# A change to a kernel

A Trainium2 kernel in raw Bass. Each change is traced through the code before it is run; then its result is given, and at the end why.

## The inputs

From the reference program:

~~~python
kernel_name = 'mk_prb_d1_jaxref_r8_8cc22e'
~~~

The reference program's inputs, by name, type and shape:

~~~text
L0_attn_x: float32 [32, 256, 128]
L0_attn_Wq: float32 [128, 128]
L0_attn_Wk: float32 [128, 128]
L0_attn_Wv: float32 [128, 256]
L0_attn_Wg: float32 [128, 256]
L0_attn_Wgk: float32 [128, 4]
L0_attn_bgk: float32 [4]
L0_attn_Wo: float32 [256, 128]
L0_attn_gnorm_w: float32 [64]
L0_ffn_gate_w: float32 [128, 8]
L0_ffn_w1: float32 [8, 128, 512]
L0_ffn_b1: float32 [8, 512]
L0_ffn_w2: float32 [8, 512, 128]
L0_ffn_b2: float32 [8, 128]
~~~

## The kernel

This version passes the check below. Parts that the changes do not touch are left out, as marked.

~~~python
from contextlib import ExitStack
import concourse.bass as bass
from concourse import mybir
ALU = mybir.AluOpType
ACT = mybir.ActivationFunctionType
AX = mybir.AxisListType
F32 = mybir.dt.float32
BF16 = mybir.dt.bfloat16
I32 = mybir.dt.int32
F32R = mybir.dt.float32r
P = 128
# ... lines 12 to 17 stand in the diff
    return not isinstance(i, int) or 0 <= i * 2 + j + d < n
class Chain:
    def __init__(self, eng, sem, per_step):
        self.eng, self.sem, self.per_step = eng, sem, per_step
    def begin(self, step):
        self.base, self.n = step * self.per_step, 0
    def up(self, ins):
        ins.then_inc(self.sem, 1)
        self.n += 1
    def wait(self):
        self.eng.wait_ge(self.sem, self.base + self.n)
    def end(self):
        assert self.n == self.per_step
def build_layer(nc, x, Wq, Wk, Wv, Wg, Wgk, bgk, Wo, gnorm_w, gate_w, w1, b1, w2, b2, out):
    SEQS, SEQ, D = x.shape
    TOKENS = SEQS * SEQ
    TILES = TOKENS // P
    H = Wgk.shape[1]
    DK = Wq.shape[1] // H
    DV = Wv.shape[1] // H
    HV = H * DV
    EXP, _, FF = w1.shape
# ... lines 40 to 43 left out
    GROUPS = TILES // GT
    SUPER = GROUPS // 4
    HT = TILES // 2
    HC = HT * H
    LS = P // GT
    R = 8
    BLOCKS = TILES + EXP - 1
    TURNS = -(-BLOCKS // R)
    TAIL = BLOCKS - (TURNS - 1) * R
    ROWS = TURNS * R
    XW = D + 4
    CLEARS = 12
    BR = ROWS // CLEARS
    WB = FF + FC + D
    TE = TILES * EXP
    TH = TILES * H
    KC = TE // P
    BAND = (2 * KC - 1) * P
    x_t = x.rearrange("s (k p) d -> p (s k) d", p=P)
# ... lines 63 to 69 stand in the diff
            return ctx.enter_context(nc.sbuf_tensor(name, shape, dt))
        def ps(name, shape):
            return ctx.enter_context(nc.psum_tensor(name, shape, F32))
        def sem(name):
            return ctx.enter_context(nc.semaphore(name))
        ident = sb("ident", [P, P])
        centre = sb("centre", [P, P])
        upto = sb("upto", [P, P])
        sixteenth = sb("sixteenth", [P, P])
        neg_half_ident = sb("neg_half_ident", [P, P])
        one_col = sb("one_col", [P, 1])
        before = sb("before", [P, P], BF16)
        onesb = sb("onesb", [P, P], BF16)
        band_i = sb("band_i", [P, BAND], I32)
        band = sb("band", [P, BAND], BF16)
        iota_i = sb("iota_i", [P, P], I32)
        iota_f = sb("iota_f", [P, P])
        ids = sb("ids", [P, TILES], I32)
        rev_i = sb("rev_i", [P, EXP], I32)
# ... lines 89 to 108 left out
        x_all = sb("x_all", [P, TILES, XW])
        stats = sb("stats", [P, TILES, 6])
        msum = sb("msum", [P, TILES])
        mdif = sb("mdif", [P, TILES])
        msq = sb("msq", [P, TILES])
        vpe = sb("vpe", [P, TILES])
        rstd = x_all[:, :, D + 2]
        lg = sb("lg", [P, TILES, NL])
        lmax = sb("lmax", [P, TILES])
        d_all = sb("d_all", [P, TILES, EXP])
        ex = sb("ex", [P, TILES, EXP])
        sumex = sb("sumex", [P, TILES])
        z = sb("z", [P, HT, H])
        az = sb("az", [P, HC])
        ez = sb("ez", [P, HC])
        l1 = sb("l1", [P, HC])
        lnv = sb("lnv", [P, HT, H])
        g_half = sb("g_half", [P, HC])
# ... lines 127 to 133 stand in the diff
        onehot = sb("onehot", [P, TILES, EXP], BF16)
        count = sb("count", [P, KC], BF16)
        count_bc = sb("count_bc", [P, KC, P], BF16)
        tot_i = sb("tot_i", [P, EXP], I32)
        nb_i = sb("nb_i", [P, EXP], I32)
        cb = [sb(f"cb{q}", [P, 2 * EXP]) for q in range(2)]
        base = sb("base", [P, EXP])
        slot_f = sb("slot_f", [P, TILES, EXP])
        pos = sb("pos", [P, TILES])
        pos_i = sb("pos_i", [P, TILES], I32)
        blank = sb("blank", [P, BR, XW])
        isge = sb("isge", [P, BLOCKS, EXP - 1])
        be_f = sb("be_f", [P, BLOCKS])
        be = sb("be", [P, BLOCKS], I32)
        x_hi = [sb(f"x_hi{j}", [P, SEQ], F32R) for j in range(2)]
        x_lo = [sb(f"x_lo{j}", [P, SEQ], F32R) for j in range(2)]
        gcB = [sb(f"gcB{j}", [P, 2 * H, P]) for j in range(2)]
        E = [sb(f"E{j}", [P, 2, H * P]) for j in range(2)]
# ... lines 152 to 169 left out
        sidx = [sb(f"sidx{j}", [P, 1], I32) for j in range(R)]
        xg = [sb(f"xg{j}", [P, XW]) for j in range(R)]
        xgn = [sb(f"xgn{j}", [P, D]) for j in range(4)]
        xgT = [sb(f"xgT{j}", [P, P]) for j in range(2)]
        wbuf = [t[:].rearrange("p k n -> p (k n)")[:, 0:WB] for t in (gcB[0], gcB[1], E[0], E[1])]
        hid = [t[:].rearrange("p k (c n) -> p (k c) n", n=P) for t in (v_sb[0], th)]
        yb = [sb(f"yb{j}", [P, D]) for j in range(2)]
        yw = [sb(f"yw{j}", [P, D]) for j in range(R)]
        psQK = ps("psQK", [P, 512])
        psVG = ps("psVG", [P, 2, 512])
        psKS = ps("psKS", [P, 512])
        psA = ps("psA", [P, 2, 512])
        psO = ps("psO", [P, 512])
        psT = ps("psT", [P, 512])
        ps_terms = [psKS[:, 0:2 * HC], psT[:, P:P + 2 * HC]]
        lgT = [t[:].rearrange("p k n -> p (k n)") for t in (og, on)]
        x_loaded = [sem(f"x_loaded{g}") for g in range(GROUPS)]
        wr_loaded = sem("wr_loaded")
# ... lines 188 to 194 stand in the diff
        res_stored = [sem(f"res_stored{j}") for j in range(2)]
        xg_loaded = [sem(f"xg_loaded{j}") for j in range(R)]
        scattered = [sem(f"scattered{j}") for j in range(R)]
        pool_consts = sem("pool_consts")
        dve_stats = sem("dve_stats")
        rstd_ready = sem("rstd_ready")
        xt_ps_ready = sem("xt_ps_ready")
        xT_copied = sem("xT_copied")
        wr_centred = sem("wr_centred")
        wr_padded = sem("wr_padded")
        w_centred = sem("w_centred")
        w_hi_ready = sem("w_hi_ready")
        lgT_ps_ready = sem("lgT_ps_ready")
        lgT_copied = sem("lgT_copied")
        lg_ps_ready = sem("lg_ps_ready")
        lg_copied = sem("lg_copied")
        b1_ps_ready = sem("b1_ps_ready")
        b1_copied = sem("b1_copied")
        dve_route = sem("dve_route")
        act_decay = sem("act_decay")
# ... lines 215 to 225 left out
        dve_late = sem("dve_late")
        wo_scaled = sem("wo_scaled")
        sort_cleared = sem("sort_cleared")
# ... lines 229 to 232 left out
        qk_ready = sem("qk_ready")
# ... lines 234 to 240 left out
        oT_ps_ready = sem("oT_ps_ready")
        wo_ready = sem("wo_ready")
# ... lines 243 to 246 left out
        e_ready = sem("e_ready")
# ... lines 248 to 256 left out
        e_masked = sem("e_masked")
# ... lines 258 to 268 left out
        STATS_N = HT + 5
        DECAY_N = 6
        W_LOADS = 1 + EXP * (1 + FC)
        MS_N, Y_N = 2, 2
        LAST = SEQS - 1
        block = ctx.enter_context(nc.Block())
        @block.sync
        def _(sp):
            def load_x(g):
                sp.dma_start(x_all[:, g * GT:(g + 1) * GT, 0:D], x_t[:, g * GT:(g + 1) * GT, :]).then_inc(x_loaded[g], 16)
            for g in range(GROUPS - GT):
                load_x(g)
            sp.dma_start(bgk_bc[:], bgk.partition_broadcast(P)).then_inc(small_loaded, 16)
            for a in range(2):
                sp.dma_start(gn_col[a * DV:(a + 1) * DV, :], gnorm_w.rearrange("(d a) -> d a", a=1)).then_inc(small_loaded, 16)
            sp.dma_start(b1_rows[:], b1.rearrange("e (c f) -> (e c) f", f=P)).then_inc(small_loaded, 16)
            sp.dma_start(wo_raw[:], Wo.rearrange("(a p) d -> p a d", p=P)).then_inc(small_loaded, 16)
            for g in range(GROUPS - GT, GROUPS):
                load_x(g)
# ... lines 288 to 306 stand in the diff
            def store_res(i, j):
# ... lines 308 to 318 stand in the diff
                    sp.wait_ge(qe_ready, s + 1)
                    load_eq(i + 1, j)
                if inside(i, j, -3, SEQS):
                    store_res(*turn(i, j, -3, 2))
# ... lines 323 to 340 stand in the diff
                    clear(4 + j * 4 + k)
                step(2, j)
            with sp.Fori(3, 3 + EXP // 2) as i:
                for j in range(2):
                    step(i, j)
                    e = bass.ds((i - 3) * 2 + j, 1)
                    sp.dma_start(w1b[:, e, 0:FF], w1[e, :, :].rearrange("e d f -> d e f")).then_inc(w_loaded, 16)
            with sp.Fori(3 + EXP // 2, SEQS // 4 + 1) as i:
                for j in range(2):
                    step(i, j)
            sp.wait_ge(hi_ready, EXP * FC * D // SEQ)
            sp.wait_ge(lo_ready, EXP * FC * D // SEQ)
            with sp.Fori(SEQS // 4 + 1, SEQS // 4 + 1 + EXP // 2) as i:
                for j in range(2):
                    step(i, j)
                    e = bass.ds((i - SEQS // 4 - 1) * 2 + j, 1)
                    for c in range(FC):
                        sp.dma_start(w2_sb[:, e, c, :], w2[e, c * P:(c + 1) * P, :].rearrange("e f d -> f e d")).then_inc(w_loaded, 16)
            with sp.Fori(SEQS // 4 + 1 + EXP // 2, SEQS // 2 - 1) as i:
                for j in range(2):
                    step(i, j)
            def load_block(i, j):
                b = i * R + j
                if not (isinstance(i, int) and i == 0):
                    sp.wait_ge(dve_y, (b - R + 1) * Y_N)
                sp.dma_start(xg[j][:], sorted_dram[bass.ds(b * P, P), :]).then_inc(xg_loaded[j], 16)
            sp.wait_ge(placed, TILES * 16)
            for j in range(R):
                load_block(0, j)
            for s in range(SEQS - 2, SEQS + 1):
                step(s // 2, s % 2)
            for s in range(SEQS - 2, SEQS):
                store_res(s // 2, s % 2)
            with sp.Fori(1, TURNS - 1) as i:
                for j in range(R):
                    load_block(i, j)
            for j in range(TAIL):
                load_block(TURNS - 1, j)
            for j in range(2):
                sp.wait_ge(res_stored[j], SEQS // 2 * 16)
        @block.gpsimd
        def _(pool):
            c = [0]
# ... lines 384 to 405 left out
            const(nc.gpsimd.memset(onesb[:], 1.0))
            const(nc.gpsimd.memset(headmask[:], 0.0))
            const(nc.gpsimd.memset(qmask[:], 0.0))
            for q in range(2):
                const(nc.gpsimd.memset(cb[q][:, 0:EXP], 0.0))
            pool.wait_ge(pool_consts, c[0])
            const(nc.gpsimd.affine_select(out=upto[:], in_=upto[:], pattern=[[1, P]], compare_op=ALU.is_ge,
                                          fill=0.0, base=0, channel_multiplier=-1))
            const(nc.gpsimd.affine_select(out=neg_half_ident[:], in_=neg_half_ident[:], pattern=[[1, P]], compare_op=ALU.is_equal,
                                          fill=0.0, base=0, channel_multiplier=-1))
            const(nc.gpsimd.affine_select(out=before[:], in_=before[:], pattern=[[1, P]], compare_op=ALU.is_ge,
                                          fill=0.0, base=-1, channel_multiplier=-1))
            for h in range(H):
                pool.wait_ge(pool_consts, c[0])
                const(nc.gpsimd.memset(headmask[h * DK:(h + 1) * DK, h * DV:(h + 1) * DV], 1.0))
                const(nc.gpsimd.memset(qmask[h * DK:(h + 1) * DK, h % 2:h % 2 + 1], float(DK) ** -0.5))
            pool.wait_ge(pool_consts, c[0])
            const(nc.gpsimd.iota(iota_i[:], pattern=[[1, P]], base=0, channel_multiplier=0))
# ... lines 424 to 429 stand in the diff
                                        fill=0.0, base=-(KC - 1) * P - 1, channel_multiplier=-1).then_inc(band_made, 1)
            def mask_dec(i, j):
                s = i * 2 + j
                pool.wait_ge(e_ready, s + 1)
                pool.sem_inc(tick, 1)
                nc.gpsimd.affine_select(out=E[j][:], in_=E[j][:], pattern=[[0, 2 * H], [1, P]], compare_op=ALU.is_ge,
                                        fill=0.0, base=0, channel_multiplier=-1).then_inc(e_masked, 1)
            def rms_step(i, j):
                s = i * 2 + j
                pool.wait_ge(dve_ms, (s + 1) * MS_N)
                nc.gpsimd.tensor_tensor(rms[:], msn[:], neg_half[:, 0:2 * H], ALU.pow).then_inc(rms_ready, 1)
            def place_rows(t):
                if t < TILES:
                    pool.sem_inc(tick, 1)
                    nc.gpsimd.indirect_dma_start(out=sorted_dram, out_offset=bass.IndirectOffsetOnAxis(ap=pos_i[:, t:t + 1], axis=0),
# ... lines 445 to 468 stand in the diff
                b = i * R + j
                pool.wait_ge(dve_y, (b + 1) * Y_N)
                pool.wait_ge(sidx_ready, b + 1)
                pool.sem_inc(tick, 1)
                nc.gpsimd.indirect_dma_start(out=out_rows, out_offset=bass.IndirectOffsetOnAxis(ap=sidx[j][:], axis=0),
                                             in_=yw[j][:], in_offset=None, bounds_check=TOKENS - 1, oob_is_err=False,
                                             compute_op=ALU.add).then_inc(scattered[j], 16)
            for j in range(2):
                pool.wait_ge(res_stored[j], SEQS // 2 * 16)
            for j in range(R):
                scatter(0, j)
            with pool.Fori(1, TURNS - 1) as i:
                for j in range(R):
                    scatter(i, j)
            for j in range(TAIL):
                scatter(TURNS - 1, j)
            for j in range(R):
                pool.wait_ge(scattered[j], (TURNS if j < TAIL else TURNS - 1) * 16)
        @block.tensor
        def _(pe):
# ... lines 489 to 504 left out
            ps_lg = [psT, psT, psT, psT]
# ... lines 506 to 516 left out
            def logits_back(S):
# ... lines 518 to 520 left out
                if S == 2:
                    pe.wait_ge(act_decay, 5)
# ... lines 523 to 527 left out
            def decay_sums(a):
                pe.wait_ge(dve_route, ROUTE[f"g{a}"])
                pe.wait_ge(act_decay, a * DECAY_N + 3)
# ... lines 531 to 533 left out
                nc.tensor.matmul(psT[:, 0:P], g_half[:], upto[:], start=True, stop=False)
                nc.tensor.matmul(psT[:, 0:P], lnv[:].rearrange("p t h -> p (t h)"), neg_half_ident[:], start=False, stop=True).then_inc(pe_decay, 1)
# ... lines 536 to 540 left out
            def transpose_b1():
                pe.wait_ge(small_loaded, SMALL * 16)
                pe.wait_ge(lg_copied, 2)
                nc.tensor.transpose(psT[:, 3 * P:3 * P + EXP * FC], b1_rows[:], ident[0:EXP * FC, 0:EXP * FC]).then_inc(b1_ps_ready, 1)
            oh = onehot[:].rearrange("p t e -> p (t e)")
            def count_tokens():
                pe.wait_ge(dve_route, ROUTE["onehot"])
                for a in range(KC):
                    last = nc.tensor.matmul(psT[:, 2 * P + a:2 * P + a + 1], oh[:, a * P:(a + 1) * P], onesb[:, 0:1], start=True, stop=True)
                last.then_inc(count_ready, 1)
            def count_totals():
                pe.wait_ge(dve_route, ROUTE["count"])
                pe.wait_ge(band_made, 1)
                for a in range(KC):
                    last = nc.tensor.matmul(psT[:, 2 * P:2 * P + EXP], count_bc[:, a, :], band[:, BAND - EXP:BAND], start=(a == 0), stop=(a == KC - 1))
                last.then_inc(total_ready, 1)
            def slots(n):
                at = slice(n * TE // 2, (n + 1) * TE // 2)
                pe.wait_ge(dve_route, ROUTE["count"])
                nc.tensor.matmul(psT[:, 2 * P:4 * P], before[:], oh[:, at], start=True, stop=False)
                for a in range(KC):
                    b = (KC - 1 - a) * P + n * TE // 2
                    last = nc.tensor.matmul(psT[:, 2 * P:4 * P], count_bc[:, a, :], band[:, b:b + TE // 2], start=False, stop=(a == KC - 1))
                last.then_inc(slot_ready, 1)
            def proj_qk(i, j):
# ... lines 566 to 569 left out
                if not (isinstance(i, int) and s == 0):
                    pe.wait_ge(qk_copied, s)
                    if isinstance(i, int) and s == 1:
# ... lines 573 to 578 left out
                last.then_inc(qk_ready, 1)
            def proj_vg(i, j):
                s = i * 2 + j
                parts = [(x_hi[j], w_hi), (x_hi[j], w_lo), (x_lo[j], w_hi)]
                if not (isinstance(i, int) and s == 0):
# ... lines 584 to 594 left out
            def scores(i, j):
                s = i * 2 + j
                if not (isinstance(i, int) and s == 0):
# ... lines 598 to 621 left out
            def outputs(i, j):
                s = i * 2 + j
                if not (isinstance(i, int) and s == 0):
# ... lines 625 to 632 left out
            def transpose_on(i, j):
                s = i * 2 + j
                pe.wait_ge(dve_on, (s + 1))
                if not (isinstance(i, int) and s == 0):
                    pe.wait_ge(res_ready, s)
                for k in range(2):
                    for a in range(2):
                        last = nc.tensor.transpose(psT[:, (2 * k + a) * P:(2 * k + a + 1) * P], on[:, k, a * P:(a + 1) * P], ident[:])
                last.then_inc(oT_ps_ready, 1)
            def project_out(i, j):
                s = i * 2 + j
                pe.wait_ge(oT_copied, s + 1)
                for k in range(2):
                    for a in range(2):
                        last = nc.tensor.matmul(psT[:, k * D:(k + 1) * D], oT[:, 2 * k + a, :], wo_sb[:, a, :],
                                                start=(a == 0), stop=(a == 1))
                last.then_inc(wo_ready, 1)
            def step(i, j, extra=None):
                if inside(i, j, 0, SEQS):
                    first_keys(i, j)
                    scores(i, j)
                if inside(i, j, 1, SEQS):
                    proj_qk(*turn(i, j, 1, 2))
                    proj_vg(*turn(i, j, 1, 2))
                if inside(i, j, 0, SEQS):
                    state(i, j)
                if inside(i, j, -2, SEQS):
                    project_out(*turn(i, j, -2, 2))
                if extra:
                    extra()
                if inside(i, j, 0, SEQS):
                    outputs(i, j)
                if inside(i, j, -1, SEQS):
                    transpose_on(*turn(i, j, -1, 2))
            xT_flat = xT_all[:].rearrange("p s n -> p (s n)")
            pe.wait_ge(first_consts, 3)
            for a in range(8):
                nc.tensor.matmul(psT[:, 0:P], ident[:], ident[:], start=True, stop=True)
# ... lines 671 to 721 left out
            pe.wait_ge(act_decay, DECAY_N + 5)
# ... lines 723 to 725 left out
            step(1, 0, extra=count_tokens)
            step(1, 1, extra=count_totals)
            step(2, 0, extra=lambda: slots(0))
            step(2, 1, extra=lambda: slots(1))
            with pe.Fori(3, SEQS // 2 - 1) as i:
                for j in range(2):
                    step(i, j)
            last = SEQS // 2 - 1
            step(last, 0)
            psXT = [psQK, psKS]
            psY = [psA[:, 0, :], psA[:, 1, :]]
            def transpose_rows(i, j):
                b = i * R + j
                pe.wait_ge(xgn_ready, b + 1)
                if not (isinstance(i, int) and b < 2):
                    pe.wait_ge(xgT_copied, b - 1)
                nc.tensor.transpose(psXT[j % 2][:, 0:P], xgn[j % 4][:], ident[:]).then_inc(xgT_ps_ready, 1)
            def layer1(i, j):
# ... lines 744 to 746 left out
                if not (isinstance(i, int) and b < 2):
# ... lines 748 to 752 left out
            def layer2(i, j, e):
                b = i * R + j
                pe.wait_ge(gelu_done, b + 1)
                if isinstance(i, int) and b < 2:
# ... lines 757 to 759 left out
                for c in range(FC):
                    last = nc.tensor.matmul(psY[j % 2][:, 0:D], hid[j % 2][:, c, :],
                                            w2_sb[:, bass.ds(e, 1), c, :].rearrange("p a d -> p (a d)"),
                                            start=(c == 0), stop=(c == FC - 1))
                last.then_inc(y_ready, 1)
            def expert_of(b):
                return pe.value_load(be[0:1, bass.ds(b, 1)], min_val=0, max_val=EXP - 1)
            def block_step(i, j, back=True):
# ... lines 768 to 770 left out
                if not (isinstance(i, int) and i * R + j + 1 >= BLOCKS):
                    transpose_rows(*turn(i, j, 1, R))
                if back:
                    layer2(*turn(i, j, -1, R), e)
            pe.wait_ge(dve_late, LATE + 4)
# ... lines 776 to 796 left out
            with pe.Fori(1, TURNS - 1) as i:
# ... lines 798 to 803 left out
        def _(act):
# ... lines 805 to 812 left out
            def copy_xT(g):
                act.wait_ge(xt_ps_ready, g + 1)
                nc.scalar.copy(xT_flat[:, g * GT * P:(g + 1) * GT * P], psA[:, g % 2, :]).then_inc(xT_copied, 1)
            def pad_wr():
                act.wait_ge(wr_centred, 1)
                act.wait_ge(first_consts, 6)
                nc.scalar.copy(wr_pad[:, 0:NL], psVG[:, 1, 0:NL]).then_inc(wr_padded, 1)
            def w_high():
                act.wait_ge(w_centred, 1)
                nc.scalar.copy(w_hi[:, 0:2 * P], psQK[:, 0:2 * P]).then_inc(w_hi_ready, 1)
                nc.scalar.copy(w_hi[:, 2 * P:2 * P + HV], psVG[:, 0, 0:HV]).then_inc(w_hi_ready, 1)
                nc.scalar.activation(w_hi[:, 2 * P + HV:], psVG[:, 0, HV:2 * HV], ACT.Copy, scale=0.5).then_inc(w_hi_ready, 1)
            ps_lgT = [psO, psKS, psO, psO]
            def copy_lgT(S):
                act.wait_ge(lgT_ps_ready, S + 1)
                if S >= 2:
                    act.wait_ge(lg_ps_ready, S - 1)
                nc.scalar.copy(lgT[S % 2], ps_lgT[S][:]).then_inc(lgT_copied, 1)
            def copy_lg(S):
                act.wait_ge(lg_ps_ready, S + 1)
                n = GT * GT
                nc.scalar.copy(lg[:, S * n:(S + 1) * n, :].rearrange("p (g k) n -> p g k n", k=GT),
                               psT[:].rearrange("p (k g n) -> p g k n", g=GT, n=LS)[:, :, :, 0:NL]).then_inc(lg_copied, 1)
            def log_var(a):
                act.wait_ge(dve_stats, (a + 1) * STATS_N)
                nc.scalar.activation(lnv[:], vpe[:, a * HT:(a + 1) * HT].unsqueeze(2).to_broadcast([P, HT, H]), ACT.Ln).then_inc(act_decay, 1)
            def inv_std(a):
                act.wait_ge(act_decay, a * DECAY_N + 1)
                nc.scalar.activation(rstd[:, a * HT:(a + 1) * HT], lnv[:, :, 0], ACT.Exp, scale=-0.5).then_inc(rstd_ready, 1)
            def log_gate(a):
                act.wait_ge(dve_route, ROUTE[f"az{a}"])
                nc.scalar.activation(ez[:], az[:], ACT.Exp, scale=-1.0).then_inc(act_decay, 1)
                act.wait_ge(act_decay, a * DECAY_N + 2)
# ... lines 846 to 852 stand in the diff
                act.wait_ge(dve_route, ROUTE[f"gdiff{a}"])
                nc.scalar.activation(e_k[:, a * HT:(a + 1) * HT, :].rearrange("p t h -> p (t h)"), gdiff[:, a * HC:(a + 1) * HC], ACT.Exp).then_inc(act_decay, 1)
            def copy_b1():
                act.wait_ge(pe_decay, 1)
                nc.scalar.copy(w1b[:, :, FF:FF + FC], psT[:, 3 * P:3 * P + EXP * FC].rearrange("p (e c) -> p e c", c=FC)).then_inc(b1_copied, 1)
            def soft_exps():
                act.wait_ge(dve_route, ROUTE["dr"])
                nc.scalar.activation(ex[:], d_all[:], ACT.Exp).then_inc(ex_ready, 1)
            ngcf = ngc[:].rearrange("p t h -> p (t h)")
            def copy_qk(i, j):
                s = i * 2 + j
                act.wait_ge(qk_ready, s + 1)
                if not (isinstance(i, int) and s == 0):
                    act.wait_ge(k0_ready, s)
                    act.wait_ge(a_ready, s * 2)
                for b in range(2):
                    nc.scalar.activation(qb[:, b, :], psQK[:, 0:SEQ], ACT.Identity, scale=qmask[:, b:b + 1])
                nc.scalar.copy(kT[:], psQK[:, SEQ:2 * SEQ]).then_inc(qk_copied, 1)
            def tanh(i, j):
                s = i * 2 + j
                act.wait_ge(vg_ready, s + 1)
                if not (isinstance(i, int) and s == 0):
                    act.wait_ge(gate_ready, s)
                for k in range(2):
                    last = nc.scalar.activation(th[:, k, :], psVG[:, k, HV:2 * HV], ACT.Tanh,
                                                scale=x_all[:, bass.ds(s * 2 + k, 1), D + 2:D + 3].rearrange("p a d -> p (a d)"))
                last.then_inc(th_ready, 1)
            def copy_v(i, j):
                s = i * 2 + j
                act.wait_ge(vg_ready, s + 1)
                if not (isinstance(i, int) and s < 2):
                    act.wait_ge(o_ready, s - 1)
                nc.scalar.copy(v_sb[j][:], psVG[:, :, 0:HV]).then_inc(v_copied, 1)
            def exp_dec(i, j):
                s = i * 2 + j
                act.wait_ge(gcB_loaded[j], (i + 1) * 16)
                if not (isinstance(i, int) and s < 2):
                    act.wait_ge(p_ready, (s - 1) * 2)
                for k in range(2):
                    for h in range(H):
                        last = nc.scalar.activation(E[j][:, k, h * P:(h + 1) * P], gcB[j][:, k * H + h, :], ACT.Exp,
                                                    bias=ngcf[:, bass.ds((s * 2 + k) * H + h, 1)])
                last.then_inc(e_ready, 1)
            def square(i, j):
                s = i * 2 + j
                act.wait_ge(o_ready, s + 1)
                if not (isinstance(i, int) and s == 0):
                    act.wait_ge(dve_ms, (s - 1) * MS_N + 1)
                nc.scalar.activation(sq[:].rearrange("p k n -> p (k n)"), psO[:], ACT.Square).then_inc(sq_ready, 1)
            def copy_oT(i, j):
                s = i * 2 + j
                act.wait_ge(oT_ps_ready, s + 1)
                if not (isinstance(i, int) and s == 0):
                    act.wait_ge(wo_ready, s)
                nc.scalar.copy(oT[:].rearrange("p a t -> p (a t)"), psT[:]).then_inc(oT_copied, 1)
            def split_hi(i, j):
                s = i * 2 + j
                nc.scalar.copy(x_hi[j][:], xT_all[:, bass.ds(s, 1), :].rearrange("p a n -> p (a n)")).then_inc(hi_ready, 1)
            def step(i, j):
                if inside(i, j, 1, SEQS):
                    split_hi(*turn(i, j, 1, 2))
                if inside(i, j, 0, SEQS):
                    exp_dec(i, j)
                if inside(i, j, -1, SEQS):
                    square(*turn(i, j, -1, 2))
                if inside(i, j, -2, SEQS):
                    copy_oT(*turn(i, j, -2, 2))
                if inside(i, j, 1, SEQS):
                    copy_qk(*turn(i, j, 1, 2))
                    tanh(*turn(i, j, 1, 2))
                    copy_v(*turn(i, j, 1, 2))
# ... lines 924 to 947 left out
            decay_rows(0)
# ... lines 949 to 973 left out
            decay_rows(1)
# ... lines 975 to 980 left out
            step(1, 0)
            step(1, 1)
            soft_exps()
            with act.Fori(2, SEQS // 2 - 1) as i:
                for j in range(2):
                    step(i, j)
            last = SEQS // 2 - 1
            for j in range(2):
                step(last, j)
            psXT = [psQK, psKS]
            def copy_rows(i, j):
                b = i * R + j
                act.wait_ge(xgT_ps_ready, b + 1)
                if not (isinstance(i, int) and b < 2):
                    act.wait_ge(h_ready, b - 1)
                nc.scalar.copy(xgT[j % 2][:], psXT[j % 2][:, 0:P]).then_inc(xgT_copied, 1)
            def gelu(i, j):
                b = i * R + j
                act.wait_ge(h_ready, b + 1)
                if not (isinstance(i, int) and b < 2):
                    act.wait_ge(y_ready, b - 1)
                if isinstance(i, int) and b < 2:
# ... lines 1003 to 1007 left out
            def block_step(i, j):
                if not (isinstance(i, int) and i * R + j + 1 >= BLOCKS):
                    copy_rows(*turn(i, j, 1, R))
# ... lines 1011 to 1024 left out
            with act.Fori(1, TURNS - 1) as i:
# ... lines 1026 to 1030 left out
        def _(dve):
# ... lines 1032 to 1048 left out
            def split_lo(i, j):
                s = i * 2 + j
                dve.wait_ge(hi_ready, s + 1)
                nc.vector.tensor_tensor(x_lo[j][:], xT_all[:, bass.ds(s, 1), :].rearrange("p a n -> p (a n)"), x_hi[j][:].bitcast(F32), ALU.subtract).then_inc(lo_ready, 1)
# ... lines 1053 to 1076 left out
            def decay_gates(a):
                dve.wait_ge(act_decay, a * DECAY_N + 3)
                then(nc.vector.scalar_tensor_tensor(g_half[:], zf, 0.0, l1[:], ALU.min, ALU.subtract), f"g{a}")
            def decay_terms(a):
                n = ngc[:, a * HT:(a + 1) * HT, :].rearrange("p t h -> p (t h)")
                dve.wait_ge(pe_decay, 2 * a + 2)
                if a == 1:
                    dve.wait_ge(act_decay, a * DECAY_N + 5)
# ... lines 1085 to 1097 left out
            def scale_logits():
                dve.wait_ge(rstd_ready, 2)
                then(nc.vector.tensor_tensor(d_all[:], d_all[:], bc(rstd[:].unsqueeze(2), [P, TILES, EXP]), ALU.mult), "dr")
# ... lines 1101 to 1105 left out
            def read_counts():
                dve.wait_ge(count_ready, 1)
                then(nc.vector.tensor_copy(count[:], psT[:, 2 * P:2 * P + KC]))
            def spread_counts():
                then(nc.vector.tensor_copy(count_bc[:], bc(count[:].unsqueeze(2), [P, KC, P])), "count")
            def read_totals():
                dve.wait_ge(total_ready, 1)
                then(nc.vector.tensor_scalar(tot_i[:], psT[:, 2 * P:2 * P + EXP], float(P - 1), None, ALU.add))
# ... lines 1114 to 1122 left out
            def read_slots(n):
                half = slice(n * HT, (n + 1) * HT)
                dve.wait_ge(slot_ready, n + 1)
                nc.vector.tensor_tensor(slot_f[:, half, :], psT[:, 2 * P:4 * P].rearrange("p (t e) -> p t e", e=EXP),
# ... lines 1127 to 1132 left out
            c_late = Chain(dve, dve_late, LATE + 4)
# ... lines 1134 to 1156 left out
            def mean_square(i, j):
# ... lines 1158 to 1162 left out
                if not (isinstance(i, int) and s == 0):
                    dve.wait_ge(rms_ready, s)
                c_ms.up(nc.vector.scalar_tensor_tensor(msn[:].rearrange("p (k h) -> p k h", h=H), ms[:].rearrange("p (k h) -> p k h", h=H), DV * RMS_EPS,
                                                       bc(vpe[:, bass.ds(s * 2, 2)].unsqueeze(2), [P, 2, H]), ALU.add, ALU.mult))
                c_ms.end()
            def take_q0():
                dve.wait_ge(qk_copied, 1)
                nc.vector.tensor_scalar(qe[0][:], psQK[:, P:SEQ], float(DK) ** -0.5, None, ALU.mult).then_inc(q0_taken, 1)
            def scale_q0():
                dve.wait_ge(eqB_loaded[0], 16)
                dve.wait_ge(q0_taken, 1)
                nc.vector.tensor_tensor(qe[0][:], qe[0][:], eqB[0][:], ALU.mult).then_inc(qe_ready, 1)
            def scale_q(i, j):
                s = i * 2 + j
                dve.wait_ge(eqB_loaded[j], (i + 1) * 16)
                dve.wait_ge(qk_copied, s + 1)
                if not (isinstance(i, int) and s < 2):
                    dve.wait_ge(o_ready, s - 1)
# ... lines 1181 to 1187 stand in the diff
                    dve.wait_ge(a_ready, s * 2 + r + 1)
                    nc.vector.tensor_tensor(pr[:, r, :].rearrange("p (k n) -> p k n", k=2), psA[:, r, :].rearrange("p (k n) -> p k n", k=2),
                                            E[j][:, :, r * SEQ:(r + 1) * SEQ], ALU.mult).then_inc(p_ready, 1)
            def decay_k(i, j):
                s = i * 2 + j
                dve.wait_ge(k0_ready, s + 1)
                nc.vector.tensor_tensor(kd[:].rearrange("p (h d) -> p h d", d=DK), psKS[:, 0:P].rearrange("p (h d) -> p h d", d=DK),
                                        bc(e_k[:, bass.ds(s * 2, 1), :].rearrange("p a h -> p (a h)").unsqueeze(2), [P, H, DK]), ALU.mult).then_inc(kd_ready, 1)
            def gated(i, j):
                s = i * 2 + j
                dve.wait_ge(sq_ready, s + 1)
                nc.vector.tensor_tensor(og[:].rearrange("p k n -> p (k n)"), psO[:], gate[j][:].rearrange("p k n -> p (k n)"), ALU.mult).then_inc(og_ready, 1)
            def normed(i, j):
                s = i * 2 + j
                dve.wait_ge(og_ready, s + 1)
                dve.wait_ge(rms_ready, s + 1)
                if not (isinstance(i, int) and s == 0):
                    dve.wait_ge(oT_ps_ready, s)
                nc.vector.tensor_tensor(on[:].rearrange("p k (h d) -> p (k h) d", d=DV), og[:].rearrange("p k (h d) -> p (k h) d", d=DV),
                                        bc(rms[:].unsqueeze(2), [P, 2 * H, DV]), ALU.mult).then_inc(dve_on, 1)
            def copy_state(i, j):
                s = i * 2 + j
                dve.wait_ge(s_ready, s + 1)
                if not (isinstance(i, int) and s == 0):
# ... lines 1212 to 1218 left out
            def residual(i, j):
                s = i * 2 + j
                dve.wait_ge(wo_ready, s + 1)
                if not (isinstance(i, int) and s < 2):
                    dve.wait_ge(res_stored[j], i * 16)
                nc.vector.tensor_tensor(res[j][:], psT[:, 0:2 * D].rearrange("p (k d) -> p k d", d=D), x_all[:, bass.ds(s * 2, 2), 0:D],
                                        ALU.add).then_inc(res_ready, 1)
            def step(i, j, aside=None, read=None):
                s = i * 2 + j
                if inside(i, j, 0, SEQS):
                    make_gate(i, j)
                if inside(i, j, 1, SEQS):
                    split_lo(*turn(i, j, 1, 2))
                if aside:
                    aside()
                if inside(i, j, -1, SEQS):
                    mean_square(*turn(i, j, -1, 2))
                if inside(i, j, 0, SEQS):
                    decay_k(i, j)
                    probs(i, j)
                if inside(i, j, -1, SEQS):
                    gated(*turn(i, j, -1, 2))
                if inside(i, j, 0, SEQS):
                    copy_state(i, j)
                if inside(i, j, -1, SEQS):
                    normed(*turn(i, j, -1, 2))
                if inside(i, j, 1, SEQS):
                    scale_q(*turn(i, j, 1, 2))
                if read:
                    read()
                if inside(i, j, -2, SEQS):
                    residual(*turn(i, j, -2, 2))
# ... lines 1251 to 1281 left out
            dve.wait_ge(act_decay, DECAY_N)
# ... lines 1283 to 1303 left out
            step(1, 0, aside=scale_logits, read=read_counts)
            step(1, 1, aside=spread_counts, read=read_totals)
            dve.wait_ge(act_decay, 2 * DECAY_N)
            step(2, 0, aside=block_starts, read=lambda: read_slots(0))
            step(2, 1, aside=row_terms, read=lambda: read_slots(1))
            step(3, 0, aside=positions)
            step(3, 1, aside=sort_data)
            step(4, 0, aside=block_experts)
            step(4, 1)
            c_late.end()
            with dve.Fori(5, SEQS // 2 - 1) as i:
                for j in range(2):
                    step(i, j)
            last = SEQS // 2 - 1
            step(last, 0)
            c_y = Chain(dve, dve_y, Y_N)
            psY = [psA[:, 0, :], psA[:, 1, :]]
            def expert_of(i, j):
                return dve.value_load(be[0:1, bass.ds(i * R + j, 1)], min_val=0, max_val=EXP - 1)
            def copy_w(i, j, e):
                b = i * R + j
                if isinstance(i, int) and b < 4:
                    dve.wait_ge(*[(e_ready, SEQS - 1), (e_ready, SEQS), (p_ready, SEQS * 2 - 2), (p_ready, SEQS * 2)][b])
                else:
                    dve.wait_ge(gelu_done, b - 3)
                nc.vector.tensor_copy(wbuf[j % 4], w1b[:, bass.ds(e, 1), :].rearrange("p a n -> p (a n)")).then_inc(w_copied, 1)
            def norm_rows(i, j):
                b = i * R + j
                dve.wait_ge(xg_loaded[j], (i + 1) * 16)
                if not (isinstance(i, int) and b < 4):
                    dve.wait_ge(xgT_ps_ready, b - 3)
                nc.vector.tensor_scalar(xgn[j % 4][:], xg[j][:, 0:D], xg[j][:, D + 2:D + 3], xg[j][:, D + 3:D + 4], ALU.mult, ALU.add).then_inc(xgn_ready, 1)
            def weigh(i, j):
                b = i * R + j
                c_y.begin(b)
                if not (isinstance(i, int) and i == 0):
# ... lines 1340 to 1346 left out
            def block_step(i, j, e):
                if not (isinstance(i, int) and i * R + j + 3 >= BLOCKS):
                    copy_w(*turn(i, j, 3, R), e)
                if not (isinstance(i, int) and i * R + j + 3 >= BLOCKS):
                    norm_rows(*turn(i, j, 3, R))
                if j + 1 < R and not (isinstance(i, int) and i * R + j + 4 >= BLOCKS):
                    e = expert_of(*turn(i, j, 4, R))
# ... lines 1354 to 1382 left out
            with dve.Fori(1, TURNS - 1) as i:
                e = expert_of(*turn(i, 0, 3, R))
# ... lines 1385 to 1390 left out
LATE = 5
SMALL = 5
PLACE_FROM = 7
# ... lines 1394 to 1396 left out
def kernel(**inputs):
# ... lines 1398 to 1403 left out
    for name in _INS:
        a = _np.ascontiguousarray(inputs[name])
        arrays[f"in_{name}_dram"] = a
        args.append(nc.dram_tensor(f"in_{name}_dram", a.shape, _mybir.dt.from_np(a.dtype), kind="ExternalInput").ap())
    shape = inputs["L0_attn_x"].shape
    args.append(nc.dram_tensor("out_0_dram", shape, _mybir.dt.float32, kind="ExternalOutput").ap())
# ... lines 1410 to 1412 left out
~~~

## The check

Each version is built for the chip and then run in the instruction-level simulator with its race detector on. The run must end, and the outputs must be finite and agree with the reference within bounds. A version can fail by a data race, a semaphore race, a deadlock, NaN or inf, wrong values, a read of memory that it has not written, or a refusal by the build. The simulator fills memory that was never written with NaN and refuses most reads of bytes that still belong to an earlier tile.

## Change 1, to the kernel above

~~~diff
--- before.py
+++ after.py
@@ -12,6 +12,8 @@
 LN_EPS = 1e-5
 RMS_EPS = 1e-5
 GATE_NORM = 16.0
+NEVER = -1e30
+GAP = 32
 def turn(i, j, d, n):
     return i + (j + d) // n, (j + d) % n
 def inside(i, j, d, n):
@@ -63,7 +65,9 @@
     out_rows = out.rearrange("s n d -> (s n) d")
     out_t = out.rearrange("s (k p) d -> p (s k) d", p=P)
     sorted_dram = nc.dram_tensor("sorted_rows", [ROWS * P, XW], F32).ap()
-    gc_dram = nc.dram_tensor("decay_rows", [TH, P], F32).ap()
+    gc_dram = nc.dram_tensor("decay_rows", [2 * 2 * H, P], F32).ap()
+    padded_dram = nc.dram_tensor("decay_rows_padded", [TH, 2 * P], F32)
+    masked_dram = [nc.dram_tensor(f"decay_masked{j}", [P, 2 * H * P + GAP + 1], F32) for j in range(2)]
     eq_dram = nc.dram_tensor("decay_exp_rows", [TH, P], F32).ap()
     with ExitStack() as ctx:
         def sb(name, shape, dt=F32):
@@ -127,7 +131,7 @@
         ngc = sb("ngc", [P, TILES, H])
         gdiff = sb("gdiff", [P, TH])
         e_k = sb("e_k", [P, TILES, H])
-        gcT = sb("gcT", [P, 2, P])
+        gcT = sb("gcT", [P, 2, 2 * P])
         eqT = sb("eqT", [P, 2, P])
         val = sb("val", [P, TILES, EXP])
         vmax = sb("vmax", [P, TILES])
@@ -188,7 +192,10 @@
         small_loaded = sem("small_loaded")
         proj_loaded = sem("proj_loaded")
         w_loaded = sem("w_loaded")
-        gc_stored = [sem(f"gc_stored{a}") for a in range(2)]
+        gc_stored = sem("gc_stored")
+        padded_stored = [sem(f"padded_stored{a}") for a in range(2)]
+        dec_masked = [sem(f"dec_masked{j}") for j in range(2)]
+        pad_made = sem("pad_made")
         eq_stored = [sem(f"eq_stored{a}") for a in range(2)]
         eqB_loaded = [sem(f"eqB_loaded{j}") for j in range(2)]
         gcB_loaded = [sem(f"gcB_loaded{j}") for j in range(2)]
@@ -288,19 +295,33 @@
             cleared = sorted_dram.rearrange("(p a n) c -> p a n c", p=P, n=BR)
             def clear(k):
                 sp.dma_start(cleared[:, k:k + 1, :, :].rearrange("p a n c -> p (a n) c"), blank[:]).then_inc(sort_cleared, 16)
-            gc_rows = gc_dram.rearrange("(a p) t -> p a t", p=P)
+            padded_rows = padded_dram.ap().rearrange("(a p) t -> p a t", p=P)
             eq_rows = eq_dram.rearrange("(a p) t -> p a t", p=P)
-            def store_decays(a):
-                sp.wait_ge(act_decay, a * DECAY_N + 4)
-                sp.dma_start(gc_rows[:, a, :], gcT[:, a, :]).then_inc(gc_stored[a], 16)
+            def store_first_rows():
+                sp.wait_ge(act_decay, 4)
+                sp.dma_start(gc_dram, gcT[0:2 * 2 * H, 0, 0:P]).then_inc(gc_stored, 16)
+            def store_exps(a):
                 sp.wait_ge(act_decay, a * DECAY_N + 5)
                 sp.dma_start(eq_rows[:, a, :], eqT[:, a, :]).then_inc(eq_stored[a], 16)
-            store_decays(0)
-            sp.wait_ge(gc_stored[0], 16)
+            def store_padded(a):
+                sp.wait_ge(act_decay, a * DECAY_N + 4)
+                sp.wait_ge(pad_made, 1)
+                sp.dma_start(padded_rows[:, a, :], gcT[:, a, :]).then_inc(padded_stored[a], 16)
+            ROW = 2 * H * P
+            def fill_gaps(j):
+                sp.dma_start(bass.AP(masked_dram[j], ROW, [[ROW + GAP + 1, P], [1, GAP + 1]]), gcT[:, 0, P:P + GAP + 1]).then_inc(dec_masked[j], 16)
+            def mask_rows(i, j):
+                s = i * 2 + j
+                sp.dma_start(masked_dram[j].ap()[:, 0:ROW].rearrange("p (r t) -> p r t", t=P),
+                             bass.AP(padded_dram, s * (2 * H * 2 * P), [[1, P], [2 * P, 2 * H], [1, P]])).then_inc(dec_masked[j], 16)
             def load_gc(i, j):
                 s = i * 2 + j
-                sp.dma_start(gcB[j][:].rearrange("p h t -> p (h t)"),
-                             gc_dram[bass.ds(s * 2 * H, 2 * H), :].rearrange("r t -> (r t)").partition_broadcast(P)).then_inc(gcB_loaded[j], 16)
+                if isinstance(i, int) and s < 2:
+                    src = gc_dram[bass.ds(s * 2 * H, 2 * H), :].rearrange("r t -> (r t)").partition_broadcast(P)
+                else:
+                    sp.wait_ge(dec_masked[j], (i + 1) * 16)
+                    src = bass.AP(masked_dram[j], 0, [[ROW + GAP, P], [1, ROW]])
+                sp.dma_start(gcB[j][:].rearrange("p h t -> p (h t)"), src).then_inc(gcB_loaded[j], 16)
             def load_eq(i, j):
                 s = i * 2 + j
                 sp.dma_start(eqB[j][:], eq_dram[bass.ds((s * 2 + 1) * H, H), :].unsqueeze(1).to_broadcast([H, DK, P])).then_inc(eqB_loaded[j], 16)
@@ -308,11 +329,20 @@
                 s = i * 2 + j
                 sp.wait_ge(res_ready, s + 1)
                 sp.dma_start(out_t[:, bass.ds(s * 2, 2), :], res[j][:]).then_inc(res_stored[j], 16)
+            store_first_rows()
+            store_exps(0)
+            sp.wait_ge(gc_stored, 16)
             load_gc(0, 0)
             sp.wait_ge(eq_stored[0], 16)
             load_eq(0, 0)
             load_gc(0, 1)
             load_eq(0, 1)
+            store_padded(0)
+            for j in range(2):
+                fill_gaps(j)
+            sp.wait_ge(padded_stored[0], 16)
+            for j in range(2):
+                mask_rows(1, j)
             def step(i, j):
                 s = i * 2 + j
                 if inside(i, j, 2, SEQS):
@@ -323,18 +353,23 @@
                 if inside(i, j, 2, SEQS):
                     sp.wait_ge(e_ready, s + 1)
                     load_gc(i + 1, j)
+                if not (isinstance(i, int) and s == 0) and inside(i, j, 3, SEQS):
+                    i1, j1 = turn(i, j, 1, 2)
+                    sp.wait_ge(gcB_loaded[j1], (i1 + 1) * 16)
+                    mask_rows(i1 + 1, j1)
             sp.wait_ge(blank_made, 2)
             step(0, 0)
             clear(0)
             clear(1)
             step(0, 1)
-            store_decays(1)
+            store_exps(1)
+            store_padded(1)
             clear(2)
             clear(3)
             step(1, 0)
             sp.dma_start(w1b[:, :, FF + FC:WB], b2.partition_broadcast(P)).then_inc(w_loaded, 16)
             step(1, 1)
-            sp.wait_ge(gc_stored[1], 16)
+            sp.wait_ge(padded_stored[1], 16)
             sp.wait_ge(eq_stored[1], 16)
             for j in range(2):
                 for k in range(4):
@@ -424,6 +459,7 @@
             const(nc.gpsimd.iota(ids[:], pattern=[[P, TILES]], base=0, channel_multiplier=1))
             const(nc.gpsimd.iota(rev_i[:], pattern=[[-1, EXP]], base=EXP, channel_multiplier=0))
             assert c[0] == POOL_CONSTS
+            nc.gpsimd.memset(gcT[:, :, P:2 * P], NEVER).then_inc(pad_made, 1)
             def finish_band():
                 pool.wait_ge(first_band, 1)
                 nc.gpsimd.affine_select(out=band[:], in_=band[:], pattern=[[1, BAND]], compare_op=ALU.is_ge,
@@ -445,24 +481,21 @@
                                                  in_=x_all[:, t, :], in_offset=None).then_inc(placed, 16)
             def step(s):
                 t = (s - PLACE_FROM) * 3
-                if s < SEQS:
-                    mask_dec(*divmod(s, 2))
-                if s == PLACE_FROM:
-                    pool.wait_ge(dve_late, LATE)
-                    pool.wait_ge(sort_cleared, CLEARS * 16)
-                if s >= PLACE_FROM and t < TILES:
-                    pool.wait_ge(qk_ready, s + 2)
-                    place_rows(t)
+                if s < 2:
+                    mask_dec(0, s)
                 if s >= 1:
                     if s >= 2:
                         pool.wait_ge(dve_on, s - 1)
                     rms_step(*divmod(s - 1, 2))
                 if s == 2:
                     finish_band()
-                if s >= PLACE_FROM and t + 1 < TILES:
-                    place_rows(t + 1)
-                    pool.wait_ge(oT_ps_ready, s)
-                    place_rows(t + 2)
+                if s == PLACE_FROM:
+                    pool.wait_ge(dve_late, LATE)
+                    pool.wait_ge(sort_cleared, CLEARS * 16)
+                if s >= PLACE_FROM and t < TILES:
+                    pool.wait_ge(wo_ready, s - 1)
+                    for k in range(3):
+                        place_rows(t + k)
             for s in range(SEQS + 1):
                 step(s)
             def scatter(i, j):
@@ -846,7 +879,7 @@
                 nc.scalar.activation(l1[:], ez[:], ACT.Ln, bias=one_col[:, 0:1]).then_inc(act_decay, 1)
             def decay_rows(a):
                 act.wait_ge(pe_decay, [1, 4][a])
-                nc.scalar.copy(gcT[:, a, :], psT[:, 0:P]).then_inc(act_decay, 1)
+                nc.scalar.copy(gcT[:, a, 0:P], psT[:, 0:P]).then_inc(act_decay, 1)
             def decay_exps(a):
                 nc.scalar.activation(eqT[:, a, :], psT[:, 0:P], ACT.Exp).then_inc(act_decay, 1)
             def decay_keys(a):
@@ -1181,7 +1214,10 @@
                 nc.vector.scalar_tensor_tensor(qe[j][:], psQK[:, P:SEQ], float(DK) ** -0.5, eqB[j][:], ALU.mult, ALU.mult).then_inc(qe_ready, 1)
             def probs(i, j):
                 s = i * 2 + j
-                dve.wait_ge(e_masked, s + 1)
+                if isinstance(i, int) and s < 2:
+                    dve.wait_ge(e_masked, s + 1)
+                else:
+                    dve.wait_ge(e_ready, s + 1)
                 if not (isinstance(i, int) and s == 0):
                     dve.wait_ge(o_ready, s)
                 for r in range(2):
~~~

### Trace

1. Hunks in order.
- Constants `NEVER`, `GAP = 32`.
- DRAM: `gc_dram` shrinks to `[4H, P]`. New are `padded_dram [TH, 2P]` and `masked_dram[j] [P, 2H·P + 33]`.
- `gcT` widens to `[P, 2, 2P]`.
- Semaphores: one `gc_stored`, plus `padded_stored[a]`, `dec_masked[j]` and `pad_made`.
- SP helpers: `store_first_rows`, `store_exps`, `store_padded`, `fill_gaps`, `mask_rows`. `load_gc` reads a skewed view of `masked_dram[j]` for s ≥ 2.
- SP prologue: first loads, `store_padded(0)`, two `fill_gaps`, two `mask_rows(1, j)`.
- - SP `step`: `mask_rows` for sequence s+3, behind `gcB_loaded[j1]`. The second-half stores are split.
- Pool: memset of `gcT[:, :, P:2P]` onto `pad_made`.
- Pool `step`: `mask_dec` only for s < 2, and `place_rows` now sits behind `wo_ready`.
- ACT `decay_rows` writes `gcT[:, a, 0:P]`.
- DVE `probs` waits on `e_ready` instead of `e_masked` for s ≥ 2.

2. Sizes. `psO[:]` (512 wide) is multiplied with `gate[j]` into `og`, which is `[P, 2, HV]`, so HV = 256. `gn_col` is filled twice with DV rows, giving DV = 64 and H = 4. `gc_rows` had two halves of P rows, so TH = 256, TILES = 64, SEQS = 32. ROW = 1024, the `masked_dram` row pitch is 1057, and the read pitch is ROW + GAP = 1056. SBUF growth is 1 KiB per partition.

3. Does the skew give the causal mask? `mask_rows` writes masked[p, r·128+t] = padded_flat[s·2048 + p + 256r + t], which is gc_r[p+t] when p+t < 128 and NEVER otherwise. `load_gc` reads flat 1056p + n = 1057p + (n − p). For n = 128r + t:
- t ≥ p: column 128r + (t − p), value gc_r[t], as wanted.
- t < p, r ≥ 1: head r−1 at t' = 128 + t − p, so p + t' = 128 + t, which is pad and holds NEVER.
- t < p, r = 0: row p−1, column 1057 + t − p. With p − t ≤ 33 this is a gap column 1024..1056, NEVER from `fill_gaps`. With p − t > 33 it is head 7 at t' = 161 + t − p, and (p−1) + t' = 160 + t, which is pad.

Exp of −1e30 plus a finite bias is expected to be 0, and the input is finite. The values match the old `affine_select`.

4. Bounds. The largest `mask_rows` index is s·2048 + 127 + 1792 + 127 = s·2048 + 2046, inside 65536 for s = 31. The largest load index is 127·1056 + 1023 = 135135, below 128·1057 = 135296. `fill_gaps` ends at 1024 + 127·1057 + 32 = 135295, the last element. Both DMAs have contiguous last dims and few descriptors. The overlapping source rows are legal, since the Trainium skill (DMA: Bandwidth & Descriptors) allows a source to repeat.

5. Writers of `gcT`. `store_first_rows` waits `act_decay ≥ 4`, the count of `decay_rows(0)`, and reads columns 0:128 only. `store_padded(0)` waits `pad_made`, and `fill_gaps` is issued after that wait on SP. The Pool memset and the ACT copy touch disjoint columns. `mask_rows(1, j)` follows `padded_stored[0] ≥ 16`. Second-half rows start at sequence 16, and `padded_stored[1]` is waited before `step(2, j)`. These reads are closed by those waits.

6. Schedule of `mask_rows`. Step s = 0 is skipped. Step s = 1 has turn (1, 0), waits `gcB_loaded[0] ≥ 32` and issues `mask_rows(2, 0)`, sequence 4. In general step s masks sequence s+3 after the load of sequence s+1, issued at step s−1, has landed. That wait orders the overwrite of `masked_dram[j1]` behind its reader. The last is s = 28, sequence 31. Steps 29 onward come from static or omitted code; lines outside the diff decide the loop edges and are left out where marked.

7. The wait `sp.wait_ge(gcB_loaded[0], 32)`. Increments are `load_gc(0,0)` then `load_gc(1,0)`. The second is issued after `sp.wait_ge(e_ready, 1)`, and `exp_dec(0,0)` waited `gcB_loaded[0] ≥ 16`. Only one DMA is in flight per slot, so 32 has a single meaning.

8. Counts on `dec_masked[j]`. `fill_gaps(j)` adds 16 and `mask_rows(1, j)` adds 16. `load_gc(1, j)` waits `(1+1)·16 = 32`, the full total of both. Can two different sets of increments meet 32? The next increment is `mask_rows(2, j)`, issued on SP after `load_gc(1, j)` passed that wait. No wait ever asks for 16, where the two concurrent DMAs would be ambiguous; the Trainium skill (DMA: Bandwidth & Descriptors) warns that a partial count on a shared semaphore can be filled by the later DMA. At 32 both have landed. Next, `load_gc(2, 0)` waits 48, met only by `mask_rows(2, 0)`. The last, `load_gc(15, 1)`, waits 256 = 16 + 15·16. The two prologue DMAs write disjoint columns, 0:1024 and 1024:1057.

9. Waits removed with `mask_dec`. Pool no longer waits `e_ready` for s ≥ 2. Is `E[j]` still ordered? `exp_dec` writes it and raises `e_ready` on its last activation. `probs` waits `e_ready ≥ s+1`, the same semaphore the mask used. The overwrite is held by `act.wait_ge(p_ready, (s - 1) * 2)`. For s < 2 the chain `e_ready → mask_dec → e_masked → probs` stands, and `step(0)` and `step(1)` raise `e_masked` to 2. In `with dve.Fori(5, ...)` the else branch is taken, correctly. `load_gc` overwrites `gcB[j]` after `e_ready ≥ s+1`.

10. Pool order and deadlock. At step s Pool waits `dve_on ≥ s−1` and `dve_ms`, runs `rms_step(s−1)`, then from s = 7 waits `wo_ready ≥ s−1`. That count comes from `project_out(s−2)` in PE step s, which needs `copy_oT(s−2)`, `transpose_on(s−2)` and `normed(s−2)`, hence `rms_ready ≥ s−1`, raised in Pool step s−1. No cycle forms. At s = 7, `dve_late ≥ 5` is now waited after `rms_step(6)`; DVE raises it in the `aside` calls of steps 5 and 7, before `normed(7)` in DVE step 8, which is the first to need Pool step 8. `sort_cleared ≥ 192` comes from the SP clears, the last eight issued right before steps 4 and 5, which depend on `res_ready` for sequences up to 1. At s = 2, `finish_band` follows `rms_step(1)` as before.

11. Placement count. t = 0, 3, …, 63 at s = 7..28. `place_rows` drops t ≥ 64, so 64 DMAs raise `placed` to 1024 = `TILES * 16`. The reads of `pos_i` and `x_all` stay behind `dve_late ≥ LATE` and `sort_cleared`, both waited before the first `place_rows(0)`.

12. SP blocking. The new wait on `gcB_loaded[j1]` concerns a DMA SP has already issued. The wait on `dec_masked` concerns a DMA issued one step earlier. `pad_made` follows the Pool constants with no wait on SP's later work. None of these stalls for ever.

13. Weighing. No certain fault was found. The riskiest new access is the skewed read in `load_gc`, which crosses into row p−1's gap and head-7 columns. It is closed for content by `fill_gaps` and the pad, for order by `sp.wait_ge(dec_masked[j], (i + 1) * 16)`, and for the overwrite by `sp.wait_ge(gcB_loaded[j1], (i1 + 1) * 16)`. The residual risks are the hand-built `bass.AP` with a register offset inside `Fori`, and the two DMAs sharing `dec_masked[j]`. The forecast is a pass.

Verdict before the run: it passes the check (chance of passing: 70 in 100).

### Result

The version read memory that it had not written, or went out of bounds.

~~~text
OOBError: RegAP byte_offset=262144 out of bounds for memref decay_rows_padded with byte size max_offset=262144
~~~

## Trying a fix

The message puts a register-held start at byte 262144 of `decay_rows_padded`, whose size is also 262144 bytes: 256 rows of 256 fp32. One sequence takes 2048 elements, 8192 bytes, so the start belongs to sequence 32, one past the last. With SEQS = 32 and EXP likely 8, the last SP `Fori` runs i = 13 and 14. `inside` returns true for any register i, so step (14, 1), s = 29, takes turn (15, 0) and issues `mask_rows(16, 0)`. The new look-ahead of 3 sets this off; `load_gc` and `load_eq` look ahead by 2 and end at 31. The earlier SP loops end at i = 12 and stay in range. One repair is to give `inside` a Python integer at step 29. Unrolling this short loop does so and keeps the schedule.

~~~diff
--- before.py
+++ after.py
@@ -392,5 +392,5 @@
                     for c in range(FC):
                         sp.dma_start(w2_sb[:, e, c, :], w2[e, c * P:(c + 1) * P, :].rearrange("e f d -> f e d")).then_inc(w_loaded, 16)
-            with sp.Fori(SEQS // 4 + 1 + EXP // 2, SEQS // 2 - 1) as i:
+            for i in range(SEQS // 4 + 1 + EXP // 2, SEQS // 2 - 1):
                 for j in range(2):
                     step(i, j)
~~~

Steps 26 to 29 now carry integers, so `inside(14, 1, 3, SEQS)` compares 32 with 32 and skips the call; step 28 still masks sequence 31. `dec_masked[0]` and `dec_masked[1]` both end at 256, the count that their last loads await. No memory is added, only SP instructions. The run had already reached step 29, which speaks for the earlier masking and waits. What remains is a fault in the final steps or the block phase that the stop hid. Chance of passing: 88 in 100.

The patched version passed the check.

The pass confirms that the overrun came from the register-indexed step 29. The patched version was not run on a chip. The patch cures the fault: the call for sequence 32 is gone. It adds no wait and gives up only the compact form of a two-trip loop. "the last SP `Fori`" is false: `with sp.Fori(1, TURNS - 1) as i` comes later; the unrolled loop was the last `Fori` that calls `step`.

## Why change 1 failed

The deciding rule comes from the code: `return not isinstance(i, int) or ...` range-checks static steps only, so a loop with a register index must end early enough for the longest lookahead of its body. In the passing kernel that lookahead was 2, and 29 + 2 = 31 is in range. That protected these lines until the guard with 3 came in.

On a chip (not run) the DMA's read would start past the end of its source tensor, and its destination is `masked_dram[0]`, which no later load reads. The Trainium skill (Debugging Trainium Hangs) says an invalid address can abort a DMA. Whether this address is invalid is not settled.

The trace in hindsight. Step 6 went wrong: "The last is s = 28, sequence 31. Steps 29 onward come from static or omitted code; lines outside the diff decide the loop edges and are left out where marked." The lines were printed. After the loops, the static steps begin again at `range(SEQS - 2, SEQS + 1)`, which is s = 30, so s = 29 still belongs to a loop. The step never read the body of `inside`.

Step 4 bounded the `mask_rows` index only "for s = 31". Step 13 listed the register-offset `bass.AP` as a residual risk without running its last trip. The shared `dec_masked[j]`, its other named risk, is unchanged in the patched version, which passes; step 8 had its counts right.

To carry over. When a change adds a longer lookahead to a step whose range guard is true for register indices, run the last trip of every `Fori` that calls the step by hand and compare the computed offset with the tensor's size.
